# A change to a kernel

A Trainium2 kernel in raw Bass. Each change is traced through the code before it is run; then its result is given, and at the end why.

## The inputs

The reference program's inputs, by name, type and shape:

~~~text
L0_attn_x: float32 [4, 2048, 256]
L0_attn_in_proj_w: float32 [128, 256]
L0_attn_log_decay: float32 [64]
L0_attn_frequency: float32 [64]
L0_attn_coupling: float32 [4, 16, 16]
L0_attn_out_proj_w: float32 [256, 128]
L0_attn_gate_w: float32 [256, 256]
L0_attn_gate_b: float32 [256]
L0_attn_n1_g: float32 [256]
L0_attn_n1_b: float32 [256]
L0_attn_n2_g: float32 [256]
L0_attn_n2_b: float32 [256]
L0_attn_mlp_w1: float32 [1024, 256]
L0_attn_mlp_b1: float32 [1024]
L0_attn_mlp_w2: float32 [256, 1024]
L0_attn_mlp_b2: float32 [256]
L0_ffn_ln_gamma: float32 [256]
L0_ffn_ln_beta: float32 [256]
L0_ffn_fc1_q: int32 [256, 1024]
L0_ffn_fc1_scales: float32 [2, 1024]
L0_ffn_fc1_bias: float32 [1024]
L0_ffn_fc2_q: int32 [1024, 256]
L0_ffn_fc2_scales: float32 [8, 256]
L0_ffn_fc2_bias: float32 [256]
~~~

## The kernel

This version passes the check below. Parts that the changes do not touch are left out, as marked.

~~~python
from contextlib import ExitStack
import concourse.bass as bass
from concourse import mybir
F32 = mybir.dt.float32
F32R = mybir.dt.float32r
I32 = mybir.dt.int32
ALU = mybir.AluOpType
ACT = mybir.ActivationFunctionType
P = 128
EPS = 1e-5
ROUND_TO_INT = 12582912.0
ROUND_TO_13_BITS = 1536.0
INV_TWO_PI = 0.15915494309189535
TURN = 6.283185
def build(nc, x, in_proj_w, log_decay, frequency, coupling, out_proj_w, gate_w, gate_b, n1_g, n1_b,
          n2_g, n2_b, mlp_w1, mlp_b1, mlp_w2, mlp_b2, ln_gamma, ln_beta, fc1_q, fc1_scales, fc1_bias,
          fc2_q, fc2_scales, fc2_bias, out):
    B, T, D = x.shape
# ... lines 19 to 21 left out
    M = mlp_w1.shape[0]
    KT = D // P
    MT = M // P
    PAIRS = MT // 2
    GT = 512
    ST = GT // P
# ... lines 28 to 30 left out
    assert K2 == P and GT == 512 and D == 256 and fc1_q.shape == (D, M) and fc1_scales.shape[0] == KT
# ... lines 32 to 34 left out
    with ExitStack() as ctx:
        def sb(name, shape, dt=F32):
            return ctx.enter_context(nc.sbuf_tensor(name, shape, dt))
        def sem(name):
            return ctx.enter_context(nc.semaphore(name))
# ... lines 40 to 42 left out
        wup_hi, wup_lo = (sb(f"wup_{h}", [P, KT, M], F32R) for h in ("hi", "lo"))
        wdown_hi, wdown_lo = (sb(f"wdown_{h}", [P, MT, D], F32R) for h in ("hi", "lo"))
        fup_hi, fup_lo = (sb(f"fup_{h}", [P, KT, M], F32R) for h in ("hi", "lo"))
        fdown_hi, fdown_lo = (sb(f"fdown_{h}", [P, MT, D], F32R) for h in ("hi", "lo"))
# ... lines 47 to 58 left out
        rest = (("n2_g", n2_g, KT), ("gamma", ln_gamma, KT), ("beta", ln_beta, KT), ("b1", mlp_b1, MT),
                ("fb1", fc1_bias, MT))
        NEARLY, NREST = (sum(n for _, _, n in batch) for batch in (early, rest))
        NROW = NEARLY + NREST
        early_rows, rest_rows = sb("early_rows", [NEARLY, P]), sb("rest_rows", [NREST, P])
        vec_cols = sb("vec_cols", [P, NROW])
# ... lines 65 to 69 left out
        def col(name, k=0):
            return vec_cols[:, cols[name][0] + k:cols[name][0] + k + 1]
        eps_tile = sb("eps_tile", [P, ST])
        dots = sb("dots", [P, 1 + KT + MT])
        beta_bias = dots[:, 0:1]
# ... lines 75 to 80 stand in the diff
        xn = sb("xn", [P, ST, D])
        xT_hi, xT_lo = (sb(f"xT_{h}", [P, KT, GT], F32R) for h in ("hi", "lo"))
        rot = sb("rot", [P, 2, GT])
        scanned = sb("scanned", [P, GT])
        turned_hi, turned_lo = (sb(f"turned_{h}", [P, GT], F32R) for h in ("hi", "lo"))
        gate = sb("gate", [P, ST, D])
        mid = sb("mid", [P, 4, ST * D])
        x1, x1b, x2n = (mid[:, k, :].rearrange("p (t d) -> p t d", d=D) for k in range(3))
        hid = mid[:, 3, :].rearrange("p (m n) -> p m n", n=GT)
# ... lines 90 to 112 left out
                self.done = sem(f"{name}_done")
                self.partsd = sem(f"{name}_partsd")
                self.ratiod = sem(f"{name}_ratiod")
        st_x, st_1, st_2, st_y, st_z = (Stat(n, d) for n, d in
                                        (("sx", True), ("s1", False), ("s2", False), ("sy", True), ("sz", False)))
# ... lines 118 to 124 stand in the diff
        raw_out = flat[:, 4 * D:5 * D].rearrange("p (e k) -> p e k", k=P)
        outT = flat[:, 5 * D:6 * D]
        junk = rot[:, 1, 0:D]
        gate_fan = flat[:, 7 * D:8 * D].rearrange("p (e q) -> p e q", q=P)
        TAB = GT + GB
        tab = [flat[:, 8 * D + k * TAB:8 * D + (k + 1) * TAB] for k in range(3)]
        starts = sb("starts", [P, 2, GB])
        ffn_up = sb("ffn_up", [P, KT * M])
        ffn_scale = late[:, 0:2, :].rearrange("p a b -> p (a b)")
        ffn_down = late[:, 2:4, :].rearrange("p a b -> p (a b)")
        ps_hid = ctx.enter_context(nc.psum_tensor("ps_hid", [P, 2, 2, GT], F32))
        ps_acc = ctx.enter_context(nc.psum_tensor("ps_acc", [P, ST, D], F32))
# ... lines 137 to 139 left out
        bc_in = sem("bc_in")
        rest_in = sem("rest_in")
        rest_bc_in = sem("rest_bc_in")
        small_in = sem("small_in")
        coup_lower = sem("coup_lower")
# ... lines 145 to 150 stand in the diff
        ident_zero = sem("ident_zero")
        dve_setup = sem("dve_setup")
        cols_ps, cols_done = sem("cols_ps"), sem("cols_done")
        prep_T = sem("prep_T")
        prep_hi = sem("prep_hi")
        prep_lo = sem("prep_lo")
        outT_done = sem("outT_done")
        fan_done = sem("fan_done")
        gate_bias_made = sem("gate_bias_made")
# ... lines 160 to 164 left out
        centred = sem("centred")
        deq_done = sem("deq_done")
        fhi_done = sem("fhi_done")
        flo_done = sem("flo_done")
        fbias_ps = sem("fbias_ps")
        up_bias_made = sem("up_bias_made")
        fup_bias_made = sem("fup_bias_made")
# ... lines 172 to 193 left out
        act_done = sem("act_done")
# ... lines 195 to 207 left out
        def step(i, s):
            if isinstance(i, int) and (i == 0 or i == G):
# ... lines 210 to 213 left out
        class Stages:
            def __init__(self, front=True, mlp=True, ffn=True, final=True, next_stat=True,
                         turn_y=0, turn=1, beta=2, gate=3, out=4, norm=6, turn2=7, close=2):
                self.front, self.mlp, self.ffn, self.final, self.next_stat = front, mlp, ffn, final, next_stat
# ... lines 218 to 220 left out
            def slots(self):
                return [s for s in range(SLOTS) if (self.mlp if s < PAIRS else self.ffn)]
        def stages(i):
            on = dict(front=i + 1 < G, mlp=0 <= i < G, ffn=1 <= i <= G, final=2 <= i, next_stat=i + 2 < G)
# ... lines 225 to 242 left out
        def _(sp):
            def load_x(n, par):
                sp.dma_start(x_in[:, par, :, :], x_rows[n]).then_inc(x_loaded, 16)
            def rows(dst, batch, loaded):
                a = 0
                for _, vec, n in batch:
                    if vec.shape[0] == n * P:
                        sp.dma_start(dst[a:a + n, :], vec.rearrange("(k p) -> k p", p=P)).then_inc(loaded, 16)
                    else:
                        for half in range(2):
                            sp.dma_start(dst[a:a + 1, half * K:(half + 1) * K],
                                         vec.rearrange("(a k) -> a k", a=1)).then_inc(loaded, 16)
                    a += n
            load_x(0, 0)
            rows(early_rows, early, rows_in)
            sp.dma_start(vec_bc[:, 0, :], n1_b.partition_broadcast(P)).then_inc(bc_in, 16)
            w1_parts = mlp_w1.rearrange("(a c p) d -> a p c d", a=2, p=P)
            for half in range(2):
                sp.dma_start(raw_w1[half], w1_parts[half]).then_inc(w1_in, 16)
# ... lines 262 to 268 stand in the diff
                         fc1_q.rearrange("(k p) m -> p k m", p=P)).then_inc(q1_in, 16)
# ... lines 270 to 282 stand in the diff
                    sp.dma_start(out_rows[i - 2], zb).then_inc(stored, 16)
                if on.mlp and on.next_stat:
                    sp.wait_ge(y_done, i + 1)
                    sp.dma_start(x_in[:, par, :, :], x_rows[i + 2]).then_inc(x_loaded, 16)
            run(sp, iteration)
            sp.wait_ge(stored, 16 * G)
        @block.gpsimd
        def _(pool):
            nc.gpsimd.memset(ident[:], 0.0).then_inc(ident_zero, 1)
            pool.wait_ge(ident_zero, 1)
            nc.gpsimd.affine_select(out=ident[:], in_=ident[:], compare_op=ALU.not_equal, fill=1.0, base=0,
                                    pattern=[[-1, P]], channel_multiplier=1).then_inc(const_made, 1)
            nc.gpsimd.memset(eps_tile[:], EPS).then_inc(const_made, 1)
            nc.gpsimd.memset(half_power[:, 0, :], -0.5).then_inc(const_made, 1)
            nc.gpsimd.memset(half_power[:, 1, :], 0.5).then_inc(const_made, 1)
# ... lines 298 to 310 stand in the diff
                last = nc.gpsimd.tensor_tensor(st.var[:, 0, :], st.mv[:, :, 1], eps_tile[:, :], ALU.add)
                if st.double:
                    last = nc.gpsimd.tensor_scalar(st.var[:, 1, :], st.mv[:, :, 1], 1.0 + EPS, EPS * EPS,
                                                   ALU.mult, ALU.add)
                last.then_inc(st.eps, 1)
                nc.gpsimd.tensor_scalar(st.neg[:, :], st.mv[:, :, 0], -1.0, 0.0, ALU.mult, ALU.add)
# ... lines 317 to 327 left out
            def free_x(n):
                def f():
                    if not isinstance(n, int) or n > 0:
# ... lines 331 to 333 left out
            def couple():
                blocks = coup[:, :].rearrange("p (h k) -> p h k", k=KH)
                pool.wait_ge(small_in, 16 * 5)
                nc.gpsimd.affine_select(out=blocks, in_=coup_raw[:, :].unsqueeze(1).to_broadcast([P, 2 * H, KH]),
                                        compare_op=ALU.is_ge, fill=0.0, base=0, pattern=[[-KH, 2 * H], [0, KH]],
                                        channel_multiplier=1).then_inc(coup_lower, 1)
                pool.wait_ge(coup_lower, 1)
# ... lines 341 to 354 stand in the diff
                        if not isinstance(i, int) or i > 2:
                            pool.wait_ge(z_scaled, i - 2)
                    stat(st_z, i - 2, free_z)
                    pool.wait_ge(y_shift_done, i - 1)
                    pool.wait_ge(st_z.done, i - 1)
                    nc.gpsimd.tensor_tensor(st_z.neg[:, :], st_z.shift[:, :], y_shift[par][:, :],
                                            ALU.add).then_inc(z_shift, 1)
                    pool.wait_ge(z_scaled, i - 1)
                    nc.gpsimd.tensor_tensor(zb, zb, y[par], ALU.add).then_inc(out_done, 1)
                if on.front:
                    def free_1():
                        if not isinstance(i, int) or i >= 0:
                            pool.wait_ge(x2n_done, i + 1)
                    stat(st_1, i + 1, free_1)
                if on.mlp:
                    def free_2():
                        if not isinstance(i, int) or i > 0:
# ... lines 372 to 375 left out
                    def free_y():
                        if not isinstance(i, int) or i > 0:
# ... lines 378 to 380 left out
                if isinstance(i, int) and i == -1:
                    stat(st_x, 1, free_x(1))
                if on.front:
                    pool.wait_ge(x1_done, i + 2)
                    if on.mlp:
                        pool.wait_ge(y_done, i + 1)
                    if isinstance(i, int) and i == -1:
                        pool.wait_ge(rest_bc_in, 16 * 3)
                    nc.gpsimd.tensor_tensor(x1b, x1, over_rows(mlp_b2_bc), ALU.add).then_inc(x1b_done, 1)
# ... lines 390 to 396 stand in the diff
            def transpose(dst, src):
                k = src.partition_size()
# ... lines 399 to 405 stand in the diff
            for k in range(KT):
                transpose(staged(0)[:, k * P:(k + 1) * P], raw_in[:, k * P:(k + 1) * P])
            for k in range(KT):
                for e in range(KT):
# ... lines 410 to 415 left out
            def finish_small_weights():
# ... lines 417 to 420 left out
                for e in range(KT):
                    last = nc.tensor.matmul(ps_acc[:, 1, e * P:(e + 1) * P], gate_fan[:, e, :], ident[:],
                                            start=True, stop=True)
                last.then_inc(gate_bias_ps, 1)
            def turn_rest_rows():
                pe.wait_ge(rest_in, 16 * 5)
                transpose(ps_acc[:, 2, 0:NREST], rest_rows[:, :]).then_inc(cols_ps, 1)
            def turn_up_weights(k):
                pe.wait_ge(w1_in, 32)
                pe.wait_ge(prep_hi, 1 if k == 0 else 3)
                pe.wait_ge(prep_lo, 1 if k == 0 else 2)
                for c in range(MT):
# ... lines 433 to 453 stand in the diff
                for k in range(KT):
                    for t in range(ST):
                        last = transpose(ps_aux[:, k, t * P:(t + 1) * P], src[:, t, k * P:(k + 1) * P])
                last.then_inc(done, 1)
# ... lines 458 to 461 left out
            def rows_product(dst, t, a_hi, a_lo, w_hi, w_lo, first, final):
                return three(dst[:, t, :], a_hi, a_lo, w_hi, w_lo, start=first and t % 2 == 0, stop=final,
                             skip_group_check=True)
            def up(i, s):
                k = step(i, s)
                w_hi, w_lo, a_hi, a_lo = (wup_hi, wup_lo, x1T_hi, x1T_lo) if s < PAIRS else (fup_hi, fup_lo, yT_hi, yT_lo)
                if s == 0:
# ... lines 469 to 483 stand in the diff
                    m = 2 * (s % PAIRS) + h
                    for c in range(KT):
                        last = three(ps_hid[:, s % 2, h, :], w_hi[:, c, m * P:(m + 1) * P],
                                     w_lo[:, c, m * P:(m + 1) * P], a_hi[:, c, :], a_lo[:, c, :],
                                     start=(c == 0), stop=(c == KT - 1))
                last.then_inc(up_done, 1)
            def down(i, s):
                k = step(i, s)
# ... lines 492 to 499 stand in the diff
                    if isinstance(i, int) and i == G:
# ... lines 501 to 506 stand in the diff
                    m = 2 * (s % PAIRS) + h
                    for t in range(ST):
                        tile = slice(t * P, (t + 1) * P)
                        last = rows_product(ps_acc, t, hid_hi[:, s % 2, h, tile], hid_lo[:, s % 2, h, tile],
                                            w_hi[:, m, :], w_lo[:, m, :], first and h == 0, final and h == 1)
                last.then_inc(down_done, 1)
            def iteration(i, par, on):
                n = i + 1
                first = isinstance(i, int) and i == -1
                second = isinstance(i, int) and i == 0
# ... lines 517 to 520 left out
                def turns(place):
                    if place == on.turn_y and on.ffn:
                        if isinstance(i, int) and i == G:
# ... lines 524 to 526 left out
                    if place == on.turn and on.front:
                        if on.ffn:
                            pe.wait_ge(yT_hid, i)
                            pe.wait_ge(yT_lod, i)
                        if isinstance(i, int) and i == 0:
# ... lines 532 to 535 left out
                        if first:
                            turn_rest_rows()
                            turn_up_weights(0)
                    if place == on.beta and on.front:
# ... lines 540 to 545 left out
                        if first:
                            finish_small_weights()
                for s in range(SLOTS):
# ... lines 549 to 560 left out
                    if s == on.out and on.front:
# ... lines 562 to 564 left out
                        for t in range(ST):
                            tile = slice(t * P, (t + 1) * P)
                            last = rows_product(aux_rows, t, turned_hi[:, tile], turned_lo[:, tile],
                                                wout_hi[:, :], wout_lo[:, :], True, True)
                        last.then_inc(out_ps, 1)
# ... lines 570 to 575 stand in the diff
                    if s == 0 and on.final:
                        if not isinstance(i, int) or i != G:
                            down(i - 1, SLOTS - 1)
                    elif s > 0 and s - 1 in on.slots():
# ... lines 580 to 586 stand in the diff
            def scaled(dst, src, scale=1.0, bias=0.0):
                return nc.scalar.activation(dst, src, ACT.Identity, scale=scale, bias=bias)
            def staged(b):
                return ps_hid[:, b, :, :].rearrange("p a n -> p (a n)")
            act.dma_start(raw_in, in_proj_w).then_inc(small_in, 16)
            act.dma_start(raw_gate, gate_w.rearrange("(e p) d -> p e d", p=P)).then_inc(small_in, 16)
            act.dma_start(raw_out, out_proj_w.rearrange("(e p) k -> p e k", p=P)).then_inc(small_in, 16)
# ... lines 594 to 600 stand in the diff
                act.wait_ge(prep_T, 1)
                for k in range(KT):
                    scaled(win_hi[:, k, :], staged(0)[:, k * P:(k + 1) * P], col("n1_g", k))
                    last = scaled(wgate_hi[:, k, :], staged(0)[:, GT + k * D:GT + (k + 1) * D], col("n1_g", k))
                last.then_inc(prep_hi, 1)
# ... lines 606 to 611 left out
            def out_weights():
                act.wait_ge(prep_T, 4)
                scaled(wout_hi[:, :], staged(1)[:, GT:GT + D]).then_inc(prep_hi, 1)
            def up_weights(k):
                act.wait_ge(cols_done, 2)
                act.wait_ge(prep_T, 3 if k == 0 else 5)
                scaled(wup_hi[:, k, :], staged(k), col("n2_g", k)).then_inc(prep_hi, 1)
            def down_weights(half):
# ... lines 620 to 625 stand in the diff
                    last = scaled(fup_hi[:, k, :], ffn_up[:, k * M:(k + 1) * M], col("gamma", k))
                last.then_inc(fhi_done, 1)
            def ffn_down_weights():
                act.wait_ge(deq_done, 2)
                scaled(fdown_hi[:, :, :].rearrange("p c d -> p (c d)"), ffn_down, 0.5).then_inc(fhi_done, 1)
            def norm_rows(dst, src, st, done):
                for t in range(ST):
                    last = scaled(dst[:, t, :], src[:, t, :], st.r[:, t:t + 1], st.shift[:, t:t + 1])
                last.then_inc(done, 1)
            def high(dst, done):
                scaled(dst[:, :, :].rearrange("p a n -> p (a n)"),
                       ps_aux[:, :, :].rearrange("p a n -> p (a n)")).then_inc(done, 1)
            def activate(i, s):
                k = step(i, s)
                bias = up_bias if s < PAIRS else fup_bias
                act.wait_ge(up_done, k + 1)
                if not isinstance(k, int) or k >= 1:
                    act.wait_ge(lo_done, k)
                if not isinstance(k, int) or k >= 2:
                    act.wait_ge(down_done, k - 1)
                for h in range(2):
                    m = 2 * (s % PAIRS) + h
                    nc.scalar.activation(hid[:, h, :], ps_hid[:, s % 2, h, :], ACT.Silu, bias=bias[:, m:m + 1])
                    last = nc.scalar.activation(hid_hi[:, s % 2, h, :], ps_hid[:, s % 2, h, :], ACT.Silu,
                                                bias=bias[:, m:m + 1])
                last.then_inc(act_done, 1)
            def iteration(i, par, on):
                n = i + 1
                first = isinstance(i, int) and i == -1
                second = isinstance(i, int) and i == 0
                third = isinstance(i, int) and i == 1
                def norm_x():
                    act.wait_ge(st_x.done, n + 1)
                    if not isinstance(n, int) or n >= 1:
                        act.wait_ge(x1_done, n)
                    norm_rows(xn, x_in[:, 1 - par, :, :], st_x, xn_done)
                def turns(place):
                    if place == on.turn_y and on.ffn:
                        act.wait_ge(yT_ps, i)
                        high(yT_hi, yT_hid)
                        if third:
                            norm_x()
                    if place == on.turn and on.front:
                        act.wait_ge(xT_ps, n + 1)
                        high(xT_hi, xT_hid)
                        if first:
# ... lines 672 to 677 stand in the diff
                        act.wait_ge(zb_done, m)
                    norm_rows(yn, y[p], st_y, yn_done)
                if second:
                    norm_x()
                for s in range(SLOTS):
                    turns(s - 0.5)
                    if s == 0 and second:
# ... lines 685 to 688 left out
                    if s == PAIRS and isinstance(i, int) and i == 1:
                        act.wait_ge(fup_bias_made, 1)
                    if s in on.slots():
                        activate(i, s)
                    if s == 0 and on.ffn and not third:
                        turns(s)
                    if s == 0 and on.front and not second and not third:
                        norm_x()
                        if first:
# ... lines 698 to 705 stand in the diff
                        act.wait_ge(z_shift, i - 1)
                        for t in range(ST):
                            last = scaled(zb[:, t, :], zb[:, t, :], st_z.r[:, t:t + 1], st_z.neg[:, t:t + 1])
                        last.then_inc(z_scaled, 1)
                    if s == on.gate and on.front:
                        act.wait_ge(back_done, n + 1)
                        scaled(turned_hi[:, :], rot[:, 0, :]).then_inc(turned_hid, 1)
                        act.wait_ge(gate_pre, n + 1)
                        nc.scalar.activation(gate[:, :, :], gate[:, :, :], ACT.Tanh, scale=0.5).then_inc(gate_done, 1)
# ... lines 715 to 724 stand in the diff
                        norm_y(i, par)
            run(act, iteration)
        @block.vector
        def _(dve):
            made = [0]
# ... lines 730 to 733 left out
            def staged(b):
                return ps_hid[:, b, :, :].rearrange("p a n -> p (a n)")
            def stats(st, src, n):
                if not isinstance(n, int) or n >= 1:
# ... lines 738 to 750 left out
            nc.vector.tensor_copy(vec_cols[:, 0:NEARLY], ps_acc[:, 0, 0:NEARLY]).then_inc(cols_done, 1)
            dve.wait_ge(cols_done, 1)
            turns, whole, coarse, fine = (tiny[:, k:k + 1] for k in range(4))
            link(nc.vector.tensor_scalar(turns, col("frequency"), INV_TWO_PI, None, ALU.mult))
            link(nc.vector.tensor_scalar(whole, turns, ROUND_TO_INT, -ROUND_TO_INT, ALU.add, ALU.add))
            link(nc.vector.tensor_tensor(turns, turns, whole, ALU.subtract))
            link(nc.vector.tensor_scalar(coarse, turns, ROUND_TO_13_BITS, -ROUND_TO_13_BITS, ALU.add, ALU.add))
            link(nc.vector.tensor_tensor(fine, turns, coarse, ALU.subtract))
            def dot(k, src, vec):
                link(nc.vector.tensor_tensor_reduce(out=junk, in0=src, in1=vec, scale=1.0, scalar=0.0,
                                                    op0=ALU.mult, op1=ALU.add, accum_out=dots[:, k:k + 1]))
# ... lines 762 to 769 left out
            dve.wait_ge(prep_hi, 1)
            for k in range(KT):
                low(win_lo[:, k, :], staged(0)[:, k * P:(k + 1) * P], col("n1_g", k), win_hi[:, k, :])
                low(wgate_lo[:, k, :], staged(0)[:, GT + k * D:GT + (k + 1) * D], col("n1_g", k),
                    wgate_hi[:, k, :], prep_lo if k == KT - 1 else None)
            def small_sums():
                for e in range(KT):
# ... lines 777 to 783 stand in the diff
                last.then_inc(fan_done, 1)
                dve.wait_ge(prep_T, 2)
                nc.vector.tensor_scalar(outT, staged(1)[:, 0:D], 0.5, None, ALU.mult).then_inc(outT_done, 1)
            def gate_bias_rows():
                dve.wait_ge(gate_bias_ps, 1)
                nc.vector.tensor_copy(gate_bias[:], ps_acc[:, 1, 0:D]).then_inc(gate_bias_made, 1)
                dve.wait_ge(gate_bias_made, 1)
            def rest_columns():
                dve.wait_ge(cols_ps, 2)
                nc.vector.tensor_copy(vec_cols[:, NEARLY:NROW], ps_acc[:, 2, 0:NREST]).then_inc(cols_done, 1)
                dve.wait_ge(cols_done, 2)
            def tables():
                pos = cos_t[:, 0:TAB]
                link(nc.vector.tensor_scalar(tab[0], pos, coarse, None, ALU.mult))
                link(nc.vector.tensor_scalar(tab[1], tab[0], ROUND_TO_INT, -ROUND_TO_INT, ALU.add, ALU.add))
                link(nc.vector.tensor_tensor(tab[0], tab[0], tab[1], ALU.subtract))
                link(nc.vector.scalar_tensor_tensor(out=tab[0], in0=pos, scalar=fine, in1=tab[0],
                                                    op0=ALU.mult, op1=ALU.add))
                link(nc.vector.tensor_scalar(tab[1], tab[0], ROUND_TO_INT, -ROUND_TO_INT, ALU.add, ALU.add))
                nc.vector.tensor_tensor(tab[2], tab[0], tab[1], ALU.subtract).then_inc(tables_arg, 1)
                dve.wait_ge(tables_arg, 1)
                link(nc.vector.tensor_scalar(tab[0], tab[0], 0.25, None, ALU.add))
                link(nc.vector.tensor_scalar(tab[1], tab[0], ROUND_TO_INT, -ROUND_TO_INT, ALU.add, ALU.add))
                nc.vector.tensor_tensor(tab[0], tab[0], tab[1], ALU.subtract).then_inc(tables_arg, 1)
            def decay_table():
                dve.wait_ge(decay_tanh, 1)
                link(nc.vector.tensor_scalar(tiny[:, 6:7], tiny[:, 5:6], 0.5, 0.5, ALU.mult, ALU.add))
                link(nc.vector.tensor_scalar(decay[:], decay[:], tiny[:, 6:7], None, ALU.add))
            def out_weights():
                dve.wait_ge(prep_hi, 3)
                low(wout_lo[:, :], staged(1)[:, GT:GT + D], 1.0, wout_hi[:, :], prep_lo)
            def up_weights(k):
                dve.wait_ge(prep_hi, 2 if k == 0 else 4)
                low(wup_lo[:, k, :], staged(k), col("n2_g", k), wup_hi[:, k, :], prep_lo)
            def up_biases():
                dve.wait_ge(w1_in, 32)
                dve.wait_ge(rest_bc_in, 16 * 3)
                for m in range(MT):
                    dot(1 + KT + m, w1_rows(m), n2_b_bc)
                a = cols["b1"][0]
                nc.vector.tensor_tensor(up_bias[:], dots[:, 1 + KT:], vec_cols[:, a:a + MT],
                                        ALU.add).then_inc(up_bias_made, 1)
            def down_weights(half):
                dve.wait_ge(prep_hi, 5 + half)
                part = slice(half * MT // 2, (half + 1) * MT // 2)
                low(wdown_lo[:, part, :].rearrange("p c d -> p (c d)"), staged(half), 1.0,
                    wdown_hi[:, part, :].rearrange("p c d -> p (c d)"), prep_lo)
# ... lines 831 to 834 left out
            def later_table(q):
# ... lines 836 to 844 left out
                link(nc.vector.scalar_tensor_tensor(out=sin_t[:, part], in0=s0, scalar=c, in1=rot[:, 1, :],
                                                    op0=ALU.mult, op1=ALU.add))
            def ffn_up_weights():
                dve.wait_ge(fhi_done, 1)
                for k in range(KT):
                    low(fup_lo[:, k, :], ffn_up[:, k * M:(k + 1) * M], col("gamma", k), fup_hi[:, k, :],
                        flo_done if k == KT - 1 else None)
# ... lines 852 to 858 stand in the diff
                low(fdown_lo[:, :, :].rearrange("p c d -> p (c d)"), ffn_down, 0.5,
                    fdown_hi[:, :, :].rearrange("p c d -> p (c d)"), flo_done)
            def wide(buf):
                return buf.rearrange("p a n -> p (a n)")
            def low_of_aux(dst, hi, done):
                nc.vector.tensor_tensor(wide(dst[:, :, :]), wide(ps_aux[:, :, :]),
                                        wide(hi[:, :, :]).bitcast(F32), ALU.subtract).then_inc(done, 1)
            def low_of_hidden(i, s):
                k = step(i, s)
                dve.wait_ge(act_done, k + 1)
                if not isinstance(k, int) or k >= 2:
# ... lines 870 to 873 left out
            def iteration(i, par, on):
                n = i + 1
                first = isinstance(i, int) and i == -1
                second = isinstance(i, int) and i == 0
                third = isinstance(i, int) and i == 1
                def recur():
                    if isinstance(n, int):
# ... lines 881 to 887 left out
                    nc.vector.scalar_tensor_tensor(out=rot[:, 0, :], in0=ps_aux[:, 0, :], scalar=beta_bias,
                                                   in1=cos_t[:, table], op0=ALU.add, op1=ALU.mult)
                    for to, of in halves:
                        last = nc.vector.scalar_tensor_tensor(
                            out=rot[to, 1, :], in0=ps_aux[of, 0, :], scalar=beta_bias[of, :],
                            in1=sin_t[of, table], op0=ALU.add, op1=ALU.mult)
                    last.then_inc(rot_done, 1)
                    if second:
                        low_of_hidden(0, 0)
                    dve.wait_ge(rot_done, n + 1)
                    nc.vector.tensor_tensor(rot[:, 0, :], rot[:, 0, :], rot[:, 1, :],
                                            ALU.add).then_inc(turned_in, 1)
                    if isinstance(n, int) and n == 0:
# ... lines 901 to 907 left out
                    nc.vector.tensor_tensor_scan(scanned[:], decay[:], rot[:, 0, :], start, ALU.mult,
                                                 ALU.add).then_inc(scan_done, 1)
# ... lines 910 to 920 left out
                def turns(place):
                    if place == on.turn_y and on.ffn:
                        dve.wait_ge(yT_hid, i)
                        low_of_aux(yT_lo, yT_hi, yT_lod)
                    if place == on.turn and on.front:
                        dve.wait_ge(xT_hid, n + 1)
                        low_of_aux(xT_lo, xT_hi, xT_lod)
                        if first:
# ... lines 929 to 935 left out
                def add_y(m, p):
# ... lines 937 to 939 left out
                    for t in range(ST):
                        last = nc.vector.scalar_tensor_tensor(
                            out=y[p][:, t, :], in0=x1b[:, t, :], scalar=st_2.r[:, t:t + 1],
                            in1=x_in[:, p, t, :], op0=ALU.mult, op1=ALU.add)
# ... lines 944 to 949 left out
                    stats(st_x, x_in[:, p, :, :], m + 2)
                for s in range(SLOTS):
                    turns(s - 0.5)
                    if s == 0 and second:
# ... lines 954 to 959 stand in the diff
                        low_of_hidden(i, s)
                    if s == 0 and third:
# ... lines 962 to 968 stand in the diff
                    if s == 0 and on.final:
                        dve.wait_ge(down_done, step(i - 1, SLOTS - 1) + 1)
                        nc.vector.tensor_tensor(zb, ps_acc[:, :, :], zb, ALU.add).then_inc(z_done, 1)
                        dve.wait_ge(z_done, i - 1)
                        if not isinstance(i, int) or i > 2:
                            dve.wait_ge(z_scaled, i - 2)
# ... lines 975 to 982 stand in the diff
                        dve.wait_ge(turned_hid, n + 1)
                        nc.vector.tensor_tensor(turned_lo[:, :], rot[:, 0, :], turned_hi[:, :].bitcast(F32),
                                                ALU.subtract).then_inc(turned_lod, 1)
                        dve.wait_ge(gate_ps, n + 1)
                        if first:
                            gate_bias_rows()
                        nc.vector.tensor_tensor(gate[:, :, :], aux_rows, over_rows(gate_bias[:]),
# ... lines 990 to 997 stand in the diff
                        nc.vector.scalar_tensor_tensor(out=gate[:, :, :], in0=gate[:, :, :], scalar=1.0,
                                                       in1=aux_rows, op0=ALU.add, op1=ALU.mult).then_inc(gated, 1)
                        if second:
                            low_of_hidden(i, s)
                    if s == 4 and on.mlp:
                        dve.wait_ge(down_done, step(i, PAIRS - 1) + 1)
                        dve.wait_ge(x1b_done, i + 1)
                        nc.vector.tensor_tensor(x1b, ps_acc[:, :, :], x1b, ALU.add).then_inc(x2_done, 1)
                    if s == on.turn2 and second:
                        low_of_x1T()
                    if s == on.out and on.front:
                        dve.wait_ge(st_x.ratiod, n + 1)
                        dve.wait_ge(gated, n + 1)
                        if on.mlp:
                            dve.wait_ge(x1b_done, n)
                            dve.wait_ge(x2n_done, n)
                        for t in range(ST):
                            last = nc.vector.scalar_tensor_tensor(
                                out=x1[:, t, :], in0=xn[:, t, :], scalar=st_x.ratio[:, t:t + 1],
                                in1=gate[:, t, :], op0=ALU.mult, op1=ALU.add)
                        last.then_inc(x1_done, 1)
                        dve.wait_ge(x1_done, n + 1)
                        stats(st_1, x1, n)
                        if first:
                            dve.wait_ge(x_loaded, 16 * 2)
# ... lines 1023 to 1036 stand in the diff
                        for t in range(ST):
                            last = nc.vector.scalar_tensor_tensor(
# ... lines 1039 to 1050 stand in the diff
                        stats_of_next(i, par)
            run(dve, iteration)
_INS = ["L0_attn_x", "L0_attn_in_proj_w", "L0_attn_log_decay", "L0_attn_frequency", "L0_attn_coupling",
        "L0_attn_out_proj_w", "L0_attn_gate_w", "L0_attn_gate_b", "L0_attn_n1_g", "L0_attn_n1_b",
        "L0_attn_n2_g", "L0_attn_n2_b", "L0_attn_mlp_w1", "L0_attn_mlp_b1", "L0_attn_mlp_w2", "L0_attn_mlp_b2",
# ... lines 1056 to 1072 left out
~~~

## The check

Each version is built for the chip and then run in the instruction-level simulator with its race detector on. The run must end, and the outputs must be finite and agree with the reference within bounds. A version can fail by a data race, a semaphore race, a deadlock, NaN or inf, wrong values, a read of memory that it has not written, or a refusal by the build. The simulator fills memory that was never written with NaN and refuses most reads of bytes that still belong to an earlier tile.

## Change 1, to the kernel above

~~~diff
--- before.py
+++ after.py
@@ -75,6 +75,7 @@
         gate_col = sb("gate_col", [P, KT])
         up_bias = sb("up_bias", [P, MT])
         fup_bias = sb("fup_bias", [P, MT])
+        zero_point = sb("zero_point", [P, 1])
         tiny = sb("tiny", [P, 8])
         fc2_half = sb("fc2_half", [P, D])
         x_in = sb("x_in", [P, 2, ST, D])
@@ -118,7 +119,7 @@
         raw_w1 = [tab[:, 2 * GT:4 * GT].rearrange("p (c d) -> p c d", d=D) for tab in (cos_t, sin_t)]
         def w1_rows(c):
             return raw_w1[c // ST][:, c % ST, :]
-        raw_w2 = mid[:, 2:4, :]
+        raw_w2 = [mid[:, 2 + half, :].rearrange("p (e m) -> p e m", e=KT) for half in range(2)]
         flat = late[:, :, :].rearrange("p a b -> p (a b)")
         raw_in = flat[:, 0:D]
         raw_gate = flat[:, 2 * D:2 * D + KT * D].rearrange("p (e d) -> p e d", d=D)
@@ -145,6 +146,7 @@
         coup_made = sem("coup_made")
         w1_in, w2_in = sem("w1_in"), sem("w2_in")
         q1_in, q2_in = sem("q1_in"), sem("q2_in")
+        scales1_in, scales2_in = sem("scales1_in"), sem("scales2_in")
         x_loaded = sem("x_loaded")
         stored = sem("stored")
         const_made = sem("const_made")
@@ -262,7 +264,9 @@
             rows(rest_rows, rest, rest_in)
             for k, vec in enumerate((n2_b, mlp_b2, fc2_bias)):
                 sp.dma_start(vec_bc[:, 1 + k, :], vec.partition_broadcast(P)).then_inc(rest_bc_in, 16)
-            sp.dma_start(raw_w2, mlp_w2.rearrange("(e p) m -> p e m", p=P)).then_inc(w2_in, 16)
+            w2_parts = mlp_w2.rearrange("(e p) (h m) -> h p e m", p=P, h=2)
+            for half in range(2):
+                sp.dma_start(raw_w2[half], w2_parts[half]).then_inc(w2_in, 16)
             sp.wait_ge(st_x.agg, 1)
             load_x(1, 1)
             sp.dma_start(ffn_up[:, :].bitcast(I32).rearrange("p (k m) -> p k m", m=M),
@@ -270,13 +274,13 @@
             sp.wait_ge(prep_T, 4)
             sp.wait_ge(gate_bias_ps, 1)
             sp.dma_start(ffn_scale.rearrange("p (k m) -> p k m", m=M),
-                         fc1_scales.partition_broadcast(P)).then_inc(q1_in, 16)
+                         fc1_scales.partition_broadcast(P)).then_inc(scales1_in, 16)
             sp.wait_ge(tables_sin, 2)
             sp.dma_start(ffn_down.bitcast(I32).rearrange("p (c d) -> p c d", d=D),
                          fc2_q.rearrange("(c p) d -> p c d", p=P)).then_inc(q2_in, 16)
             sp.wait_ge(deq_done, 1)
             sp.dma_start(ffn_scale.rearrange("p (c d) -> p c d", d=D),
-                         fc2_scales.partition_broadcast(P)).then_inc(q2_in, 16)
+                         fc2_scales.partition_broadcast(P)).then_inc(scales2_in, 16)
             def iteration(i, par, on):
                 if on.final:
                     sp.wait_ge(out_done, i - 1)
@@ -298,13 +302,14 @@
             nc.gpsimd.memset(carry_mask[:, 0:1], 0.0).then_inc(const_made, 1)
             nc.gpsimd.memset(carry_mask[:, 1:GB], 1.0).then_inc(const_made, 1)
             nc.gpsimd.memset(tiny[:, 4:5], -TURN).then_inc(const_made, 1)
+            nc.gpsimd.memset(zero_point[:, :], -128.0).then_inc(const_made, 1)
             nc.gpsimd.iota(cos_t[:, 0:GT], pattern=[[1, GT]], base=0, channel_multiplier=0,
                            allow_small_or_imprecise_dtypes=True).then_inc(const_made, 1)
             nc.gpsimd.iota(cos_t[:, GT:TAB], pattern=[[GT, GB]], base=0, channel_multiplier=0,
                            allow_small_or_imprecise_dtypes=True).then_inc(const_made, 1)
-            pool.wait_ge(const_made, 9)
+            pool.wait_ge(const_made, 10)
             nc.gpsimd.memset(tiny[K:K2, 4:5], TURN).then_inc(const_made, 1)
-            pool.wait_ge(const_made, 10)
+            pool.wait_ge(const_made, 11)
             def stat(st, n, free):
                 pool.wait_ge(st.agg, n + 1)
                 free()
@@ -341,14 +346,13 @@
                 nc.gpsimd.affine_select(out=blocks, in_=blocks, compare_op=ALU.is_ge, fill=0.0, base=KH - 1,
                                         pattern=[[KH, 2 * H], [0, KH]],
                                         channel_multiplier=-1).then_inc(coup_made, 1)
-            def dequantise(k, w, loaded):
-                pool.wait_ge(loaded, 32)
-                nc.gpsimd.tensor_scalar(w, w.bitcast(I32), -128.0, 0.0, ALU.add, ALU.add).then_inc(centred, 1)
+            def dequantise(k, w, scales_in):
                 pool.wait_ge(centred, k + 1)
+                pool.wait_ge(scales_in, 16)
                 nc.gpsimd.tensor_tensor(w, w, ffn_scale, ALU.mult).then_inc(deq_done, 1)
             stat(st_x, 0, free_x(0))
             couple()
-            dequantise(0, ffn_up[:, :], q1_in)
+            dequantise(0, ffn_up[:, :], scales1_in)
             def iteration(i, par, on):
                 if on.final:
                     def free_z():
@@ -390,7 +394,7 @@
                 if on.next_stat and not (isinstance(i, int) and i == -1):
                     stat(st_x, i + 2, free_x(i + 2))
                 if isinstance(i, int) and i == -1:
-                    dequantise(1, ffn_down, q2_in)
+                    dequantise(1, ffn_down, scales2_in)
             run(pool, iteration)
         @block.tensor
         def _(pe):
@@ -399,7 +403,7 @@
                 return nc.tensor.transpose(dst, src, ident[0:k, 0:k])
             def staged(b):
                 return ps_hid[:, b, :, :].rearrange("p a n -> p (a n)")
-            pe.wait_ge(const_made, 10)
+            pe.wait_ge(const_made, 11)
             pe.wait_ge(rows_in, 16 * 6)
             transpose(ps_acc[:, 0, 0:NEARLY], early_rows[:, :]).then_inc(cols_ps, 1)
             pe.wait_ge(small_in, 16 * 5)
@@ -433,21 +437,21 @@
                     last = transpose(staged(k)[:, c * P:(c + 1) * P], w1_rows(c)[:, k * P:(k + 1) * P])
                 last.then_inc(prep_T, 1)
             def turn_down_weights(half):
-                pe.wait_ge(w2_in, 16)
+                pe.wait_ge(w2_in, 32)
                 pe.wait_ge(prep_hi, 2 if half == 0 else 4)
                 pe.wait_ge(prep_lo, 3 + half)
                 for c in range(MT // 2):
                     for e in range(KT):
-                        a = e * M + (half * MT // 2 + c) * P
                         last = transpose(staged(half)[:, (KT * c + e) * P:(KT * c + e + 1) * P],
-                                         raw_w2.rearrange("p a b -> p (a b)")[:, a:a + P])
+                                         raw_w2[half][:, e, c * P:(c + 1) * P])
                 last.then_inc(prep_T, 1)
             def ffn_bias():
                 pe.wait_ge(deq_done, 1)
-                pe.wait_ge(act_done, 3)
+                pe.wait_ge(cols_done, 2)
+                pe.wait_ge(gate_bias_made, 1)
                 for m in range(MT):
                     for k in range(KT):
-                        last = nc.tensor.matmul(ps_hid[:, 0, 0, m:m + 1], ffn_up[:, k * M + m * P:k * M + (m + 1) * P],
+                        last = nc.tensor.matmul(ps_acc[:, 0, m:m + 1], ffn_up[:, k * M + m * P:k * M + (m + 1) * P],
                                                 col("beta", k), start=(k == 0), stop=(k == KT - 1))
                 last.then_inc(fbias_ps, 1)
             def turn_rows(src, done):
@@ -469,15 +473,16 @@
                     pe.wait_ge(x1T_hid, i + 1)
                     pe.wait_ge(x1T_lod, i + 1)
                     if isinstance(i, int) and i == 0:
-                        pe.wait_ge(prep_hi, 6)
-                        pe.wait_ge(prep_lo, 6)
-                if isinstance(i, int) and i == 1 and s == 0:
-                    pe.wait_ge(fup_bias_made, 1)
+                        pe.wait_ge(prep_hi, 5)
+                        pe.wait_ge(prep_lo, 5)
+                if s == 1 and isinstance(i, int) and i == 0:
+                    pe.wait_ge(prep_hi, 6)
+                    pe.wait_ge(prep_lo, 6)
                 if s == PAIRS:
                     pe.wait_ge(yT_hid, i)
                     pe.wait_ge(yT_lod, i)
                     if isinstance(i, int) and i == 1:
-                        pe.wait_ge(flo_done, 2)
+                        pe.wait_ge(flo_done, 1)
                 if not isinstance(k, int) or k >= 2:
                     pe.wait_ge(act_done, k - 1)
                 for h in range(2):
@@ -492,8 +497,9 @@
                 w_hi, w_lo = (wdown_hi, wdown_lo) if s < PAIRS else (fdown_hi, fdown_lo)
                 first, final = s % PAIRS == 0, s % PAIRS == PAIRS - 1
                 if isinstance(i, int) and i == 0 and s == 0:
-                    pe.wait_ge(cols_done, 2)
-                    pe.wait_ge(gate_bias_made, 1)
+                    pe.wait_ge(fup_bias_made, 1)
+                    pe.wait_ge(prep_hi, 6)
+                    pe.wait_ge(prep_lo, 6)
                 if s == 0 and (not isinstance(i, int) or i >= 2):
                     pe.wait_ge(z_done, i - 1)
                 if s == PAIRS:
@@ -501,6 +507,8 @@
                         pe.wait_ge(z_done, i - 1)
                     else:
                         pe.wait_ge(x2_done, i + 1)
+                    if isinstance(i, int) and i == 1:
+                        pe.wait_ge(flo_done, 2)
                 pe.wait_ge(act_done, k + 1)
                 pe.wait_ge(lo_done, k + 1)
                 for h in range(2):
@@ -570,6 +578,7 @@
                         if first:
                             turn_up_weights(1)
                             turn_down_weights(0)
+                            ffn_bias()
                             turn_down_weights(1)
                     if s == on.turn2 and on.front and not second:
                         turn_x2n()
@@ -580,7 +589,6 @@
                         down(i, s - 1)
                     if s == on.turn2 and second:
                         turn_x2n()
-                        ffn_bias()
             run(pe, iteration)
         @block.scalar
         def _(act):
@@ -594,7 +602,7 @@
             for part in range(2):
                 act.dma_start(coup_raw[part * K:(part + 1) * K, :],
                               coupling.rearrange("h j k -> (h j) k")).then_inc(small_in, 16)
-            act.wait_ge(const_made, 10)
+            act.wait_ge(const_made, 11)
             nc.scalar.activation(tiny[:, 7:8], eps_tile[:, 0:1], ACT.Silu)
             def small_weights():
                 act.wait_ge(cols_done, 1)
@@ -620,6 +628,9 @@
                 act.wait_ge(prep_T, 6 + half)
                 scaled(wdown_hi[:, half * MT // 2:(half + 1) * MT // 2, :].rearrange("p c d -> p (c d)"),
                        staged(half)).then_inc(prep_hi, 1)
+            def centre(w, loaded):
+                act.wait_ge(loaded, 16)
+                scaled(w, w.bitcast(I32), 1.0, zero_point[:, :]).then_inc(centred, 1)
             def ffn_up_weights():
                 act.wait_ge(deq_done, 1)
                 for k in range(KT):
@@ -672,6 +683,7 @@
                             up_weights(0)
                             tables()
                             out_weights()
+                            centre(ffn_up[:, :], q1_in)
                 def norm_y(m, p):
                     act.wait_ge(st_y.done, m + 1)
                     if not isinstance(m, int) or m >= 1:
@@ -698,8 +710,6 @@
                             small_weights()
                     if s > 0:
                         turns(s)
-                    if s == 0 and second:
-                        ffn_up_weights()
                     if s == 1 and third:
                         norm_y(0, 0)
                     if s == on.close and on.final:
@@ -715,10 +725,13 @@
                         if first:
                             up_weights(1)
                             down_weights(0)
-                            down_weights(1)
+                            centre(ffn_down, q2_in)
+                            ffn_up_weights()
                     if s == on.norm and on.front:
                         act.wait_ge(st_1.done, n + 1)
                         norm_rows(x2n, x1, st_1, x2n_done)
+                        if first:
+                            down_weights(1)
                         if second:
                             ffn_down_weights()
                     if s == 7 and on.mlp and not second:
@@ -777,7 +790,7 @@
                     dot(1 + e, raw_gate[:, e, :], n1_b_bc)
                 a = cols["gate_b"][0]
                 link(nc.vector.tensor_tensor(gate_col[:], dots[:, 1:1 + KT], vec_cols[:, a:a + KT], ALU.add))
-                dve.wait_ge(const_made, 10)
+                dve.wait_ge(const_made, 11)
                 for e in range(KT):
                     last = nc.vector.tensor_scalar(gate_fan[:, e, :], ident[:], 0.0, gate_col[:, e:e + 1],
                                                    ALU.mult, ALU.add)
@@ -852,7 +865,7 @@
             def ffn_up_bias():
                 dve.wait_ge(fbias_ps, 1)
                 b = cols["fb1"][0]
-                nc.vector.tensor_tensor(fup_bias[:], ps_hid[:, 0, 0, 0:MT], vec_cols[:, b:b + MT],
+                nc.vector.tensor_tensor(fup_bias[:], ps_acc[:, 0, 0:MT], vec_cols[:, b:b + MT],
                                         ALU.add).then_inc(fup_bias_made, 1)
             def ffn_down_weights():
                 dve.wait_ge(fhi_done, 2)
@@ -954,6 +967,8 @@
                         later_table(1)
                     if s == 0 and third:
                         add_y(0, 0)
+                        ffn_up_weights()
+                        ffn_down_weights()
                     if s == on.turn2 and on.front and not second:
                         low_of_x1T()
                     if s in on.slots() and not (second and s in (0, on.out)):
@@ -962,7 +977,6 @@
                         stats_of_y(0, 0)
                     if s == 1 and third:
                         stats_of_next(0, 0)
-                    if s == 2 and third:
                         later_table(2)
                     if s == 0:
                         turns(s)
@@ -975,8 +989,6 @@
                         stats(st_z, zb, i - 2)
                     if s > 0:
                         turns(s)
-                    if s == 3 and third:
-                        ffn_down_weights()
                     if s == on.gate and on.front:
                         if first:
                             out_weights()
@@ -990,8 +1002,6 @@
                                                 ALU.add).then_inc(gate_pre, 1)
                         if first:
                             up_weights(0)
-                        if second:
-                            ffn_up_weights()
                     if s == on.out and on.front:
                         dve.wait_ge(gate_done, n + 1)
                         dve.wait_ge(out_ps, n + 1)
@@ -1023,14 +1033,12 @@
                             stats(st_x, x_in[:, 1, :, :], 1)
                             up_weights(1)
                             down_weights(0)
-                            down_weights(1)
                     if s == 5 and on.mlp:
                         dve.wait_ge(x2_done, i + 1)
                         stats(st_2, x1b, i)
                         if second:
-                            ffn_up_bias()
                             link(nc.vector.tensor_scalar(fc2_half[:], fc2_b_bc, 0.5, None, ALU.mult))
-                    if s == 5 and on.ffn:
+                    if s == (6 if third else 5) and on.ffn:
                         dve.wait_ge(st_y.ratiod, i)
                         if on.final:
                             dve.wait_ge(stored, 16 * (i - 1))
@@ -1039,12 +1047,14 @@
                                 out=zb[:, t, :], in0=yn[:, t, :], scalar=st_y.ratio[:, t:t + 1],
                                 in1=fc2_half[:], op0=ALU.mult, op1=ALU.add)
                         last.then_inc(zb_done, 1)
-                    if s == 5 and on.mlp and not second:
+                    if s == (6 if third else 5) and on.mlp and not second:
                         add_y(i, par)
                     if s == 6 and on.mlp and not second:
                         stats_of_y(i, par)
                     if s == 7 and first:
+                        down_weights(1)
                         up_biases()
+                        ffn_up_bias()
                     if s == 7 and third:
                         later_table(3)
                     if s == 7 and on.next_stat and not first and not second:
~~~

### Trace

**1. Hunks in order.**
- New SBUF `zero_point` [P,1].
- `raw_w2` becomes two [P,KT,M/2] halves, `mid[:,2]` and `mid[:,3]`.
- New semaphores `scales1_in`, `scales2_in`; SP loads w2 as two DMAs, `w2_in` reaching 32; scales no longer count on `q1_in`/`q2_in`.
- Pool adds a memset; `const_made` thresholds 9/10 become 10/11 (Pool, PE, ACT, DVE).
- `dequantise` loses its centring, which moves to ACT as `centre`.
- PE: `ffn_bias` moves to iteration -1 and writes `ps_acc[:,0,0:MT]`; the waits in `up` and `down` are re-split.
- ACT: `ffn_up_weights` and both `centre` calls go to iteration -1; `down_weights(1)` follows `norm_rows(x2n, ...)`.
- DVE: `down_weights(1)` and `ffn_up_bias` at s=7 of -1; FFN low parts at s=0 of i=1; `later_table(2)` at s=1; zb and `add_y` at s=6 when third.

**2. Constant count.** Increments before Pool's first wait: ident select 1, eps 2, half_power 4, carry_mask 6, tiny 7, zero_point 8, iotas 10. The wait is 10; the TURN memset makes 11. The four printed consumers all say 11. ACT waits 11 before any `centre`, so `zero_point` is written before it is read.

**3. Shapes of w2.** `mid[:,2,:]` holds ST*D = 1024 floats. The column range of a half is M/2, so KT*M/2 = 1024 gives M=1024, MT=8, PAIRS=4. The slice `raw_w2[half][:, e, c * P:(c + 1) * P]` with c=0..3 ends at 512. The old offset `e*M + (half*4+c)*P` names the same weights. `pe.wait_ge(w2_in, 32)` is the full total of two DMAs, so partial counts cannot satisfy it.

**4. Does x2n overwrite w2 too early?** `x2n` is `mid[:,2]`, and ACT now writes it before `down_weights(1)`. Before that, ACT ran `down_weights(0)` with `act.wait_ge(prep_T, 6)`, raised by the last transpose of half 0, the only reader of `mid[:,2]`. Half 1 sits in `mid[:,3]`, which is `hid`; its first write is `activate(0,0)`, after ACT's own `prep_T` 7. The split is what makes the new order sound.

**5. Prep counters.** `prep_hi` (ACT order): small 1, up0 2, wout 3, up1 4, down0 5, down1 6. `prep_lo` (DVE order): small 1, wout 2, up0 3, up1 4, down0 5, down1 6. `up(0,0)` overwrites `ps_hid[:,0]`, which held down0: waits of 5 suffice. `up(0,1)` overwrites `ps_hid[:,1]`, which held down1: the new `s == 1` wait says 6 on both. `down(0,0)` reads `wdown` and waits 6 again.

**6. Centring.** `scaled(w, w.bitcast(I32), 1.0, zero_point[:, :])` is an in-place ACTIVATE with a per-partition bias, int32 in, fp32 out, 4 bytes each. The values become q-128, as Pool made them. The q DMA is now alone on its semaphore, so 16 is full. Pool reads `w` after `centred` k+1, incremented only by ACT in program order, and `ffn_scale` after its own semaphore reaches 16. The second scale DMA still waits `deq_done` 1, so the first multiplication has finished reading `ffn_scale`.

**7. Is there a cycle in iteration -1?**
- ACT at `turn`: `up_weights(0)`, `tables`, `out_weights` (prep_T 4), then `centre` on q1. SP issued q1 after `st_x.agg` 1, independent of this.
- SP scale1 needs prep_T 4 and `gate_bias_ps`, both PE results before `ffn_bias`. Pool `dequantise(0)` then completes: `deq_done`=1.
- PE at `out`: up1, down0, `ffn_bias` (deq_done 1, cols_done 2, gate_bias_made 1), down1 (prep_hi 4, prep_lo 4).
- ACT at `gate`: up1, down0, `centre(ffn_down)`; q2 needs `tables_sin` 2, already raised by ACT. Then `ffn_up_weights` on deq_done 1.
- Pool goes on to `stat(st_1, 0)`, which ACT's norm needs; DVE issued those statistics before its prep work. ACT `down_weights(1)` needs prep_T 7, whose PE waits are met by DVE `up_weights(1)`.
- DVE at turn2 waits x1T from ACT, which follows; only then come its `down_weights(1)` and `ffn_up_bias`. Nothing earlier waits on those two.
Every wait points backwards; no cycle appears.

**8. PSUM bank of the bias.** `ps_acc[:,0]` and `[:,1]` are 1 KiB each, one bank. Earlier users: early rows (DVE read ends with `cols_done` 1), gate bias (read ends with `gate_bias_made`). Both are waited for. Each column group opens and closes before the next `start`, so clearing the bank's bits loses no open sum, as the Trainium skill's PSUM page describes for `first_mm`. DVE reads after `fbias_ps`; the next PE write to that bank is `down(0,0)`, which waits `fup_bias_made` 1. Between them PE writes `ps_hid`, and transposes of x2n go to `ps_aux`.

**9. Removed waits.** The old `act_done` 3 and the i=1 `fup_bias_made` wait guarded `ps_hid[:,0]`, no longer used for the bias. ACT keeps `act.wait_ge(fup_bias_made, 1)` at i=1, s=PAIRS. The old `cols_done`/`gate_bias_made` waits of `down(0,0)` now stand in `ffn_bias`, earlier on PE.

**10. FFN weights at i=1.** DVE s=0 waits `fhi_done` 1 (ACT iteration -1) and 2 (ACT norm of i=0, after deq_done 2). Neither depends on DVE i=1. PE `up(1,4)` waits `flo_done` 1, `down(1,4)` waits 2: increments are from fup then fdown, in DVE order. Does `add_y(0,0)` before them damage `late`? The layout of y, yn and zb is left out; the printed order shows the fdown read only moved earlier (s=3 to s=0), still after `add_y(0,0)`, so no later writer gains ground.

**11. Moved tail of i=1.** `later_table(2)` uses `rot[:,1,:]`; DVE's own `turned_hid` wait in i=0 already covered ACT's read of rot, and the call precedes the `turns` of s=1. At s=6 the order is zb, `add_y`, `stats_of_y`; ACT's `norm_y` at s=7 waits `zb_done` and `st_y.done`. `x2_done`, which PE needs for `down(1,4)`, stays at s=4. No return dependency appears.

**12. Weighing.** No fault is found in the printed lines. The riskiest new access is the early `x2n` write over `mid[:,2]`, closed by `act.wait_ge(prep_T, 6 + half)` in `down_weights(0)`; next is the bias in `ps_acc`, closed by `pe.wait_ge(fup_bias_made, 1)`. Residual doubt lies in omitted lines, such as the aliases in `late`. The forecast is a pass.

Verdict before the run: it passes the check (chance of passing: 82 in 100).

### Result

The version passed the check.

## Why change 1 passed

A near version failed with a data race:

~~~text
RaceCondition: Single-core race (core 0)
READ(mid) without proper synchronization with prior op WRITE(mid) which is Activation instruction #31, but this READ is only synchronized with Activation instructions through #24.
Prior Instruction I-3111 : ACT Activation out=[dt.float32@mid_set+2560:[[4096, 128], [1, 256]]] in=[dt.float32@mid_set+512:[[4096, 128], [1, 256]], dt.float32@s1_shift_set+2:[[4, 128], [1, 1]], dt.float32@s1_r_set+2:[[4, 128], [1, 1]], 0] func=ActivationFunctionType.Identity 
[cut]
~~~

From that version to this one:

~~~diff
--- before.py
+++ after.py
@@ -120,5 +120,5 @@
         def w1_rows(c):
             return raw_w1[c // ST][:, c % ST, :]
-        raw_w2 = mid[:, 2:4, :]
+        raw_w2 = [mid[:, 2 + half, :].rearrange("p (e m) -> p e m", e=KT) for half in range(2)]
         flat = late[:, :, :].rearrange("p a b -> p (a b)")
         raw_in = flat[:, 0:D]
@@ -265,5 +265,7 @@
             for k, vec in enumerate((n2_b, mlp_b2, fc2_bias)):
                 sp.dma_start(vec_bc[:, 1 + k, :], vec.partition_broadcast(P)).then_inc(rest_bc_in, 16)
-            sp.dma_start(raw_w2, mlp_w2.rearrange("(e p) m -> p e m", p=P)).then_inc(w2_in, 16)
+            w2_parts = mlp_w2.rearrange("(e p) (h m) -> h p e m", p=P, h=2)
+            for half in range(2):
+                sp.dma_start(raw_w2[half], w2_parts[half]).then_inc(w2_in, 16)
             sp.wait_ge(st_x.agg, 1)
             load_x(1, 1)
@@ -436,12 +438,11 @@
                 last.then_inc(prep_T, 1)
             def turn_down_weights(half):
-                pe.wait_ge(w2_in, 16)
+                pe.wait_ge(w2_in, 32)
                 pe.wait_ge(prep_hi, 2 if half == 0 else 4)
                 pe.wait_ge(prep_lo, 3 + half)
                 for c in range(MT // 2):
                     for e in range(KT):
-                        a = e * M + (half * MT // 2 + c) * P
                         last = transpose(staged(half)[:, (KT * c + e) * P:(KT * c + e + 1) * P],
-                                         raw_w2.rearrange("p a b -> p (a b)")[:, a:a + P])
+                                         raw_w2[half][:, e, c * P:(c + 1) * P])
                 last.then_inc(prep_T, 1)
             def ffn_bias():
~~~

The easiest place to break is the first write of `x2n`, which is `mid[:, 2]`. ACT now runs `norm_rows(x2n, x1, st_1, x2n_done)` before `down_weights(1)`, so it has waited only for `prep_T` 6, the end of half 0's transposes. Half 1's transposes, which raise `prep_T` to 7, may still be reading their source. The split `raw_w2` keeps that source in `mid[:, 3]`; half 0 alone lies in `mid[:, 2]`, and `act.wait_ge(prep_T, 6 + half)` in `down_weights(0)` has already covered it. `mid[:, 3]` is also `hid`, first written after ACT's wait for 7.

In the near version both halves were interleaved. With e=0, half 1 read `a = e * M + (half * MT // 2 + c) * P`, that is 512 to 1023 of `mid[:, 2]`, or 2560 to 3071 of `mid`. The message names an Activation write at `mid_set+2560`, 256 long, from `mid_set+512`: the t=2 row of `x2n` (2048 + 2*256) made from `x1`. The READ's own line is cut, so it is likely half 1's first transpose, with PE synchronised only through Activation #24, not #31. The deciding rule, from the message, is that a read must be ordered with a prior write of the same bytes. Before the change the shared layout was safe because ACT ran `down_weights(1)` ahead of the norm.

The trace in hindsight. The forecast was right. Step 4 decided it: it names the early `x2n` write, the wait for `prep_T` 6, half 1 in `mid[:,3]`, and says "The split is what makes the new order sound", which the near version's race bears out. Recounted: M=1024, `const_made` 11, `prep_hi` and `prep_lo` reaching 6 all hold. Step 7 ("Every wait points backwards") and step 10 rest partly on left-out lines, such as the bodies of `low_of_x1T` and ACT's `tables` and the aliases in `late`. The pass settles both for the simulator; nothing was run on a chip.

To carry over. When a write into a reused staging buffer moves ahead of the second of two consuming stages, work out which bytes each stage reads. The wait for the first stage suffices only if the second stage reads none of the overwritten bytes.
